# A change to a kernel

A Trainium2 kernel in raw Bass for eight cores. Each change is traced through the code before it is run; then its result is given, and at the end why.

## The inputs

From the reference program:

~~~python
kernel_name = 'mk_adaln_d1_jaxref_r4_85a4fd'
_drawn_inputs = setup_inputs
def setup_inputs(seed: int=0):
    np.random.seed(seed)
    _w = jnp.asarray
    def _L0_attn_setup():
        import jax, jax.numpy as jnp
        import numpy as np
        B, SQ, H = (2, 512, 512)
        NH = 16
        HN = H // NH
        key = jax.random.key(seed)
        ks = jax.random.split(key, 6)
        query = jax.random.normal(ks[0], (B, SQ, H), dtype=jnp.float32)
        k_in = jax.random.normal(ks[1], (B, SQ, H), dtype=jnp.float32)
        v_in = jax.random.normal(ks[2], (B, SQ, H), dtype=jnp.float32)
        Wqkv = jax.random.normal(ks[3], (3 * H, H), dtype=jnp.float32) * (1.0 / np.sqrt(H))
        Wproj = jax.random.normal(ks[4], (H, H), dtype=jnp.float32) * (1.0 / np.sqrt(H))
        bproj = jnp.zeros((H,), dtype=jnp.float32)
        return {'query': query, 'key': k_in, 'value': v_in, 'Wqkv': Wqkv, 'Wproj': Wproj, 'bproj': bproj}
    _L0_attn_in = _L0_attn_setup()
    def _L0_ffn_setup():
        import jax, jax.numpy as jnp
        import numpy as np
        DIM = 512
        HID = 1408
        ZERO_POINT = 128.0
        def _qlinear(x, wq, scale):
            W = (wq.astype(jnp.float32) - ZERO_POINT) * scale[:, None]
            return jnp.einsum('bsd,hd->bsh', x, W)
        key = jax.random.key(seed)
        ks = jax.random.split(key, 7)
        B, S = (4, 512)
        sg = jax.random.uniform(ks[1], (HID,)) * (0.02 / np.sqrt(DIM)) + 0.0001
        su = jax.random.uniform(ks[3], (HID,)) * (0.02 / np.sqrt(DIM)) + 0.0001
        sd = jax.random.uniform(ks[5], (DIM,)) * (0.02 / np.sqrt(HID)) + 0.0001
        return {'x': jax.random.normal(ks[0], (B, S, DIM), dtype=jnp.float32), 'wq_gate': jax.random.randint(ks[2], (HID, DIM), 0, 64, dtype=jnp.int32), 's_gate': sg, 'wq_up': jax.random.randint(ks[4], (HID, DIM), 0, 64, dtype=jnp.int32), 's_up': su, 'wq_down': jax.random.randint(ks[6], (DIM, HID), 0, 64, dtype=jnp.int32), 's_down': sd}
    _L0_ffn_in = _L0_ffn_setup()
    _L0_c = _w((lambda *s: np.random.randn(*s).astype(np.float32) * 0.05)(2, 512))
    _L0_wmod = _w((lambda *s: np.random.randn(*s).astype(np.float32) * 0.05)(512, 6 * 512) * 512 ** (-0.5))
    _d = {'L0_attn_query': _L0_attn_in['query'], 'L0_attn_key': _L0_attn_in['key'], 'L0_attn_value': _L0_attn_in['value'], 'L0_attn_Wqkv': _L0_attn_in['Wqkv'], 'L0_attn_Wproj': _L0_attn_in['Wproj'], 'L0_attn_bproj': _L0_attn_in['bproj'], 'L0_ffn_wq_gate': _L0_ffn_in['wq_gate'], 'L0_ffn_s_gate': _L0_ffn_in['s_gate'], 'L0_ffn_wq_up': _L0_ffn_in['wq_up'], 'L0_ffn_s_up': _L0_ffn_in['s_up'], 'L0_ffn_wq_down': _L0_ffn_in['wq_down'], 'L0_ffn_s_down': _L0_ffn_in['s_down'], 'L0_c': _L0_c, 'L0_wmod': _L0_wmod}
    _x0 = _d['L0_attn_query']
    _d['L0_attn_query'] = jax.random.normal(jax.random.fold_in(jax.random.key(seed), 1), (2, 1024, 512), dtype=_x0.dtype)
    del _x0
    return _d
def setup_inputs(seed=0):
    import zlib
    import numpy as np
    out = dict(_drawn_inputs(seed))
    spreads = {'L0_attn_bproj': (0.0, 0.334)}
    factors = {'L0_attn_Wqkv': 3.369,
     'L0_attn_Wproj': 3.366,
     'L0_ffn_s_gate': 8.0,
     'L0_ffn_s_up': 8.0,
     'L0_ffn_s_down': 8.0}
    for name, (base, spread) in spreads.items():
        noise = np.random.default_rng([zlib.crc32(name.encode()), seed]).standard_normal(out[name].shape)
        drawn = base * np.exp(spread * noise) if base else spread * noise
        out[name] = jnp.asarray(drawn.astype(out[name].dtype))
    for name, factor in factors.items():
        out[name] = (out[name] * factor).astype(out[name].dtype)
    return out
~~~

## The kernel

This version passes the check below. Parts that the changes do not touch are left out, as marked.

~~~python
import numpy as np
import concourse.bass as bass
import concourse.mybir as mybir
from concourse.bass_utils import run_bass_kernel_spmd
FP32 = mybir.dt.float32
FP32R = mybir.dt.float32r
INT32 = mybir.dt.int32
UINT32 = mybir.dt.uint32
ALU = mybir.AluOpType
ACT = mybir.ActivationFunctionType
AX = mybir.AxisListType
CORES = 8
P = 128
B, SEQ, D = 2, 1024, 512
NTOK = B * SEQ
NH, HD = 16, 32
QUARTERS = CORES // B
OWN = SEQ // QUARTERS
OT = OWN // P
KT = D // P
CH_HEADS = NH // B
HG = P // HD
NHG = CH_HEADS // HG
NG = B * NHG
KV = CH_HEADS * HD
HID = 1408
HT = HID // P
BANK = 512
CH = BANK
NCH = NTOK // CH
CT = CH // P
NKT = SEQ // P
NMOD = 6
CA, SA, GA, GB, CB, SB = range(NMOD)
MOD_COLUMNS = (1, 0, 2, 5, 4, 3)
EPS = 1e-5
# ... lines 37 to 40 left out
USES = [("P", 0, CA), ("S", 0, CA), ("P", 0, SA), ("S", 0, SA), ("K", 0, 0), ("K", 0, 1), ("Q", 0, 0), ("V", 0, 0), ("V", 0, 1),
# ... lines 42 to 47 left out
STACK = len(K_ROWS) * HD
ROUNDS = HG * OT * 2
UNITS = NG * NKT
PAIRS = UNITS // 2
PSLOTS = 4
# ... lines 53 to 58 left out
ROUND_ORDER = [(g, h, qt, half) for b in range(B) for half in range(2)
# ... lines 60 to 72 left out
WP_HI_AT = (1, 2, 3, 4)
# ... lines 74 to 76 left out
def build(nc, x, cT, wmod, wq, wk, wv, wproj, bproj, wg, sg, wu, su, wd, sd, out):
    base = (nc.sbuf_base + 31) // 32 * 32
    mark = [base]
    def place(name, shape, dtype, at=None):
# ... lines 81 to 86 left out
    ident, _ = place("ident", [P, P], FP32)
# ... lines 88 to 94 left out
    modcol, _ = place("modcol", [P, NMOD, KT, B], FP32)
    sg_col, _ = place("sg_col", [P, HT], FP32)
    su_col, _ = place("su_col", [P, HT], FP32)
    stats, _ = place("stats", [P, CT, 6], FP32)
    meanvar, _ = place("meanvar", [P, CT, 2], FP32)
    var_eps, _ = place("var_eps", [P, CT], FP32)
    rstd, _ = place("rstd", [P, CT], FP32)
    spare, _ = place("spare", [P, 1], FP32)
    minus_half, _ = place("minus_half", [P, CT], FP32)
# ... lines 104 to 106 left out
    wmax1, _ = place("wmax1", [P, 1], FP32)
    wmax_row, _ = place("wmax_row", [1, P], FP32)
# ... lines 109 to 112 left out
        t, at = place(f"k_stack{b}", [P, NHG, HG, SEQ], FP32R)
        k_stack.append(t), at_kst.append(at)
        t, at = place(f"q_stack{b}", [P, NHG, HG, OWN], FP32R)
# ... lines 116 to 134 left out
    wp_lo, _ = place("wp_lo", [P, NG, D], FP32R, at=early)
    wp_hi, _ = place("wp_hi", [P, NG, D], FP32R)
# ... lines 137 to 141 left out
    ctx, _ = place("ctx", [P, OWN], FP32)
    rden, _ = place("rden", [P, OWN], FP32)
    ctx_hi, _ = place("ctx_hi", [P, 2, OWN], FP32R)
    ctx_lo, _ = place("ctx_lo", [P, 2, OWN], FP32R)
# ... lines 146 to 153 left out
    x1, _ = place("x1", [P, OT, D], FP32, at=at_kst[0] + 4 * HT * D)
    assert HT * D + OT * D <= NHG * HG * SEQ
    hs, _ = place("hs", [P, 2, HT, OWN], FP32R, at=at_kst[1])
    xs, _ = place("xs", [P, 2, KT, OWN], FP32R, at=at_kst[1] + 8 * HT * OWN)
# ... lines 158 to 160 left out
    x2full, _ = place("x2full", [P, KT, OWN], FP32, at=at_v + 16 * OWN)
    xn2, _ = place("xn2", [P, OT, D], FP32, at=at_wmod)
    yy, _ = place("yy", [P, OT, D], FP32, at=at_wmod + 4 * OT * D)
    S = nc.alloc_psum_tensor("S", [P, HG, BANK], FP32)
    M = nc.alloc_psum_tensor("M", [P, 2, BANK], FP32)
    A = nc.alloc_psum_tensor("A", [P, 2, BANK], FP32)
    def sem(name):
        return nc.alloc_semaphore(name)
    c_loaded, small_loaded, own_loaded, wp_loaded, rows_loaded, stored = (sem(n) for n in (
        "c_loaded", "small_loaded", "own_loaded", "wp_loaded", "rows_loaded", "stored"))
    k_restacked = [sem(f"k_restacked{ch}") for ch in range(NCH)]
    q_restacked = [sem(f"q_restacked{b}") for b in range(B)]
    k_copied = [sem(f"k_copied{ch}") for ch in range(NCH)]
    q_copied = [sem(f"q_copied{b}") for b in range(B)]
    x_loaded = [sem(f"x_loaded{i}") for i in range(2)]
    w_loaded = [sem(f"w_loaded{i}") for i in range(3)]
    wmod_loaded = [sem(f"wmod_loaded{i}") for i in range(2)]
    ffn_loaded = [sem(f"ffn_loaded{j}") for j in range(3)]
    consts_ready, selectors_ready, pool_chain, dve_chain, cond_ready = (sem(n) for n in (
        "consts_ready", "selectors_ready", "pool_chain", "dve_chain", "cond_ready"))
    var_ready, rstd_ready, xn_ready, xT_ready = (sem(n) for n in ("var_ready", "rstd_ready", "xn_ready", "xT_ready"))
    hT_hi_ready, hT_full_ready, hT_lo_ready = (sem(n) for n in ("hT_hi_ready", "hT_full_ready", "hT_lo_ready"))
    w_hi_ready, w_lo_ready = ([sem(f"{n}{i}") for i in range(3)] for n in ("w_hi_ready", "w_lo_ready"))
    use_done, part_hi = sem("use_done"), sem("part_hi")
    bank_free = [sem(f"bank_free{i}") for i in range(2)]
    ones_ready, max_ready, max_done, nmax_ready, m_turned, mrow_ready = (sem(n) for n in (
        "ones_ready", "max_ready", "max_done", "nmax_ready", "m_turned", "mrow_ready"))
    scores_ready, exp_done, pair_done, pv_done, den_done = (sem(n) for n in (
# ... lines 189 to 194 stand in the diff
    wmax_reduced, wmax_spread, wide_ready = (sem(n) for n in ("wmax_reduced", "wmax_spread", "wide_ready"))
    x1_ready, var2_ready, rstd2_ready, xn2_ready, x2T_ready, x2_hi, x2_full, x2_lo, x2_hi_late, x2_full_late, x2_lo_late = (sem(n) for n in (
        "x1_ready", "var2_ready", "rstd2_ready", "xn2_ready", "x2T_ready", "x2_hi", "x2_full", "x2_lo", "x2_hi_late", "x2_full_late", "x2_lo_late"))
    gate_done, up_done, silu_done, gated_ready, h_hi, h_lo, h_lo_last, down_done, y_scaled = (sem(n) for n in (
        "gate_done", "up_done", "silu_done", "gated_ready", "h_hi", "h_lo", "h_lo_last", "down_done", "y_scaled"))
    y_ready = [sem(f"y_ready{tt}") for tt in range(OT)]
    def wait(eng, semaphore, value):
        if value > 0:
            eng.wait_ge(semaphore, value)
    KINDS = ("K", "Q", "V")
# ... lines 205 to 214 left out
    def restack_keys(eng, ch, rows, copied=k_restacked):
        wait_evacuated(eng, ("K", ch, NHG - 1))
        at = ch % (NCH // B) * CH
        for row in rows:
            for h in range(HG):
                to = k_stack[ch // (NCH // B)][HD * row:HD * (row + 1), :, h, at:at + CH]
                of = stage[HD * h:HD * (h + 1), :, K_ROWS[row], :]
                eng.dma_start(to.bitcast(FP32), of.bitcast(FP32)).then_inc(copied[ch], 16)
    def restack_queries(eng, b, rows, copied=q_restacked):
        wait_evacuated(eng, ("Q", b * (NCH // B), 0))
        for row in rows:
            for h in range(HG):
                to = q_stack[b][HD * row:HD * (row + 1), :, h, :]
                of = q_stage[HD * h:HD * (h + 1), Q_ROWS[row], :].rearrange("d (g t) -> d g t", g=NHG)
                eng.dma_start(to.bitcast(FP32), of.bitcast(FP32)).then_inc(copied[b], 16)
# ... lines 230 to 238 left out
        return sum(not direct(before) for before in range(j + 1))
# ... lines 240 to 250 left out
        eng.wait_ge(wide_ready, 1)
        is_wide = eng.value_load(wide[0:1, 0:1])
        with eng.If(is_wide == 0):
            program(weights)
        with eng.Else():
            program(wide_weights)
    def if_wide(eng, program):
        eng.wait_ge(wide_ready, 1)
        is_wide = eng.value_load(wide[0:1, 0:1])
        with eng.If(is_wide != 0):
# ... lines 261 to 271 stand in the diff
    def _(sp):
        def load_x(ch):
            wait(sp, xT_ready, (ch - 1) * KT)
            sp.dma_start(xin[:, ch % 2, :, :], x[ch]).then_inc(x_loaded[ch % 2], 16)
        def load_mod(n):
            wait(sp, use_done, USE_AT[next(use for use in USES if use[0] == "P" and use[2] == n - 2)] + 1 if n >= 2 else 0)
            sp.dma_start(wmod_sb[:, n % 2, :, :], wmod[n]).then_inc(wmod_loaded[n % 2], 16)
        def load_w(part):
            sp.dma_start(w_raw[:, part, :, :], (wk, wq, wv)[part]).then_inc(w_loaded[part], 16)
        sp.dma_start(cond_in[:, :, :], cT).then_inc(c_loaded, 16)
# ... lines 282 to 291 left out
        restack_keys(sp, 0, range(2))
        restack_queries(sp, 0, range(1))
        load_x(3)
        restack_keys(sp, 1, range(2))
        load_mod(CB)
        load_mod(SB)
        restack_keys(sp, 2, range(2))
        restack_queries(sp, 1, range(1))
        sp.wait_ge(xT_ready, 3 * KT)
        sp.dma_start(wp_raw[:, :, :], wproj).then_inc(wp_loaded, 16)
        restack_keys(sp, 3, range(2))
        sp.wait_ge(use_done, len(USES))
        sp.dma_start(ffn_raw[0][:, :], wg).then_inc(ffn_loaded[0], 16)
        sp.dma_start(ffn_raw[1][:, :], wu).then_inc(ffn_loaded[1], 16)
        sp.dma_start(bproj_bc[:, :], bproj.rearrange("(o n) -> o n", o=1).broadcast_to([P, D])).then_inc(rows_loaded, 16)
        sp.dma_start(sd_bc[:, :], sd.rearrange("(o n) -> o n", o=1).broadcast_to([P, D])).then_inc(rows_loaded, 16)
# ... lines 308 to 321 stand in the diff
        def mod_partial(n, bank):
            for kt in range(KT):
                rows = slice(HD * kt, HD * (kt + 1))
                mm = pe.matmul(bank[rows, :], cond[:, kt, :], wmod_sb[:, n % 2, kt, :], start=True, stop=True, tile_position=(0, HD * kt))
            return mm
        def mod_sum(n, bank):
            if n in (GA, GB):
                return pe.matmul(bank, own_row[:, :], partial[:, n % 2, :], start=True, stop=True)
            for jt in range(KT):
                mm = pe.matmul(bank[:, jt * B:(jt + 1) * B], partial[:, n % 2, jt * P:(jt + 1) * P], quarter[:, 0:B], start=True, stop=True)
            return mm
        def turn_x(ch, tiles):
            pe.wait_ge(xn_ready, ch + 1)
            for kt in tiles:
                wait(pe, hT_full_ready, (ch - 1) * KT + kt + 1)
                if ch > VECTOR_SPLIT:
                    pe.wait_ge(hT_hi_ready, (ch - 1) * KT + kt + 1)
                for i in range(CT):
                    mm = pe.transpose(S[:, kt, i * P:(i + 1) * P], xin[:, ch % 2, i, kt * P:(kt + 1) * P], ident[:, :])
                mm.then_inc(xT_ready, 1)
# ... lines 342 to 356 left out
        def keys_low(n, rounds):
            _, ch, i = USES[n]
            for kt in range(KT):
                pe.wait_ge(hT_lo_ready, ch * KT + kt + 1)
                mm = pe.matmul(A[:, n % 2, :], w_hi[:, 0, kt, i * P:(i + 1) * P], hT_lo[:, ch % 2, kt, :], start=False, stop=(kt == KT - 1))
# ... lines 362 to 364 left out
        def project(n):
            rounds = list(rounds_in(USES[n]))
            kind, ch, i = USES[n]
            bank, slot = A[:, n % 2, :], ch % 2
            wait(pe, bank_free[n % 2], n // 2)
            if kind == "P":
                pe.wait_ge(wmod_loaded[i % 2], 16 * (i // 2 + 1))
                mm = mod_partial(i, bank)
            elif kind == "S":
                wait_evacuated(pe, next(use for use in USES if use[0] == "P" and use[2] == i))
                mm = mod_sum(i, bank)
            else:
                part = KINDS.index(kind)
# ... lines 378 to 387 left out
                for tile in range(2):
                    for kt in range(KT):
# ... lines 390 to 398 left out
                        mm = three(target, left, right, kt, kt == 0, kt == KT - 1)
                        if tile == 1 and kt == KT - 1:
                            mm.then_inc(use_done, 1)
                        step = tile * KT + kt
# ... lines 403 to 408 left out
        def max_scores(n):
            g, h, qt, half = ROUND_ORDER[n]
# ... lines 411 to 421 left out
        def turn_m(g, rounds):
# ... lines 423 to 425 left out
            for r in range(HG * OT):
                h, qt = r // OT, r % OT
                mm = pe.transpose(M[0:1, r // 4, r % 4 * P:(r % 4 + 1) * P], nmax[:, g % 2, h, qt:qt + 1], ident[:, :])
            mm.then_inc(m_turned, 1)
        def scores(u):
# ... lines 431 to 436 left out
            for h in range(HG):
                mm = pe.matmul(S[:, u % 2 * 2 + h // 2, h % 2 * OWN:(h % 2 + 1) * OWN], k_stack[b][0:STACK + 1, hg, h, kt * P:(kt + 1) * P],
                               q_stack[b][0:STACK + 1, hg, h, :], start=True, stop=True)
            mm.then_inc(scores_ready, 1)
        def pv(u):
# ... lines 442 to 444 left out
            if kt == 0:
                wait(pe, ctx_lo_ready, (g - 1) * OT)
            for h in range(HG):
                at = (hg * HG + h) * HD
                mm = pe.matmul(A[HD * h:HD * (h + 1), g % 2, 0:OWN], v[:, b * NKT + kt, at:at + HD], probs[:, u % PSLOTS, h, :],
                               start=(kt == 0), stop=(kt == NKT - 1), tile_position=(0, HD * h), skip_group_check=True)
            mm.then_inc(pv_done, 1)
        def den(j, tiles=range(2)):
            g = 2 * j // NKT
            if direct(j):
                terms = [probs[:, (2 * j + t) % PSLOTS, :, :] for t in tiles]
# ... lines 456 to 458 left out
            last = 2 * j % NKT == NKT - 2 and tiles[-1] == 1
            for t, term in enumerate(terms):
                for h in range(HG):
                    mm = pe.matmul(A[HD * h:HD * (h + 1), g % 2, OWN:2 * OWN], ones[:, :], term[:, h, :],
                                   start=False, stop=(last and t == len(terms) - 1), tile_position=(0, HD * h), skip_group_check=True)
            if tiles[-1] == 1:
                mm.then_inc(den_done, 1)
        def proj(g):
            if g == 0:
                pe.wait_ge(wp_lo_ready, NG)
                pe.wait_ge(mrow_ready, NG)
            for tt in range(OT):
# ... lines 471 to 477 stand in the diff
        pe.wait_ge(consts_ready, 1)
        keep_clock(24, M[:, 0, 0:P])
        pe.wait_ge(cond_ready, 1)
        pe.wait_ge(selectors_ready, 2)
        pe.wait_ge(x_loaded[0], 16)
        keep_clock(14, M[:, 0, 0:P])
        for ch in range(NCH):
            uses = uses_of(ch)
            for i, use in enumerate(uses):
                project(USE_AT[use])
                if use == ("S", 0, CA):
# ... lines 489 to 491 left out
                if use == ("S", 0, SA):
                    keep_clock(4, M[:, 0, 0:P])
# ... lines 494 to 498 left out
        for u in range(UNITS):
# ... lines 500 to 516 left out
            if u >= 4 and u % 2 == 0:
                den((u - 4) // 2)
            for n in rounds[2:]:
                max_scores(n)
            if u in PROJ_AT:
                proj(PROJ_AT[u])
            if kt == TURN_AT and g + 1 < NG:
                turn_m(g + 1, rounds.start)
        pv(UNITS - 2)
        den(PAIRS - 1, range(1))
        den(PAIRS - 2)
# ... lines 528 to 547 stand in the diff
            if weights is ffn_w:
                pe.wait_ge(wide_conv_ready, 3)
            gate_w, up_w, down_w = weights
            gate_w, up_w = (w[:, :].rearrange("p (t n) -> p t n", t=KT) for w in (gate_w, up_w))
            down_w = down_w[:, :].rearrange("p (t n) -> p t n", t=HT)
            def gate_up(ht, w, bank):
                for h in range(2):
                    for kt in range(KT):
                        mm = pe.matmul(bank, w[:, kt, ht * P:(ht + 1) * P], typed(xs[:, h, kt, :]),
                                       start=(h + kt == 0), stop=(h * kt == KT - 1))
                return mm
            def down(ht, tt, parts=range(2)):
                for h in parts:
                    if ht < HT - 1:
                        pe.wait_ge((h_hi, h_lo)[h], ht + 1)
                    else:
                        pe.wait_ge((h_hi, h_lo_last)[h], (HT, 1)[h])
                    mm = pe.matmul(M[:, tt, :], typed(hs[:, h, ht, tt * P:(tt + 1) * P]), down_w[:, ht, :],
                                   start=(h + ht == 0), stop=(h * ht == HT - 1))
                return mm
            for h, order in enumerate((range(KT), LOW_ORDER)):
                for n, kt in enumerate(order):
                    if kt < KT // 2:
# ... lines 571 to 583 stand in the diff
                gate_up(ht, up_w, up_bank(ht)).then_inc(up_done, 1)
                if ht == 2:
                    pe.wait_ge(conv_ready, 3 * PIECES)
                    pe.wait_ge(x1_ready, 1)
                if ht >= 2:
                    for tt in range(OT):
                        down(ht - 2, tt)
            for tt in range(OT):
                down(HT - 2, tt)
            for tt in range(OT):
                down(HT - 1, tt, (0,))
            for tt in range(OT):
                down(HT - 1, tt, (1,)).then_inc(down_done, 1)
        pe.wait_ge(conv_ready, 2 * PIECES)
        pe.wait_ge(ctx_ready, NG * OT)
# ... lines 599 to 601 left out
    def _(act):
# ... lines 603 to 605 left out
        def high_w(part):
            act.wait_ge(w_loaded[part], 16)
            nc.scalar.activation(w_hi[:, part, :, :], w_raw[:, part, :, :], ACT.Copy).then_inc(w_hi_ready[part], 1)
        def split_x(ch, tiles):
            if ch == 0:
                for n in (CA, SA):
                    wait_evacuated(act, ("S", 0, n))
            wait(act, use_done, USE_AT[("V", ch - 2, 1)] + 1 if ch >= 2 else 0)
            for kt in tiles:
# ... lines 615 to 617 left out
                nc.scalar.activation(hT_full[:, ch % 2, kt, :], S[:, kt, :], ACT.Identity, bias=modcol[:, SA, kt, b:b + 1],
                                     scale=modcol[:, CA, kt, b:b + 1]).then_inc(hT_full_ready, 1)
                if ch < VECTOR_SPLIT:
                    continue
                nc.scalar.activation(hT_hi[:, ch % 2, kt, :], S[:, kt, :], ACT.Identity, bias=modcol[:, SA, kt, b:b + 1],
                                     scale=modcol[:, CA, kt, b:b + 1]).then_inc(hT_hi_ready, 1)
        def evacuate(n):
            kind, ch, i = USES[n]
            bank = A[:, n % 2, :]
# ... lines 627 to 629 left out
            if kind == "P":
                wait(act, use_done, next((USE_AT[u] + 1 for u in USES if u[0] == "S" and u[2] == i - 2), 0))
                wait(act, gates_ready, 1 if i in (CB, SB) else 0)
                nc.scalar.activation(partial[:, i % 2, :], bank, ACT.Copy).then_inc(bank_free[n % 2], 1)
            elif kind in "KQ":
# ... lines 635 to 639 left out
                nc.scalar.activation(staging(USES[n])[:, 0, :], bank, ACT.Copy, scale=NORM if kind == "Q" else 1.0).then_inc(part_hi, 1)
            elif kind == "V":
                at = ch * CT + 2 * i
                nc.scalar.activation(v[:, at:at + 2, :], bank.rearrange("p (t n) -> p t n", t=2), ACT.Copy).then_inc(bank_free[n % 2], 1)
            else:
                nc.scalar.activation(gate_raw[:, i - GA, :], bank, ACT.Copy).then_inc(bank_free[n % 2], 1)
        def copy_m(g):
            act.wait_ge(m_turned, g + 1)
            nc.scalar.activation(q_stack[g // NHG][STACK:STACK + 1, g % NHG, :, :].rearrange("p h t -> p (h t)"),
                                 M[0:1, :, :].rearrange("p h t -> p (h t)"), ACT.Copy).then_inc(mrow_ready, 1)
# ... lines 650 to 656 stand in the diff
            evacuate(USE_AT[use])
        high_w(0)
        split_x(0, range(KT))
        high_w(1)
        high_w(2)
        for ch in range(NCH):
            for use in uses_of(ch)[4 if ch == 0 else 0:]:
                evacuate(USE_AT[use])
                if ch + 1 < NCH:
                    if use == TURN_X[ch]:
# ... lines 667 to 678 left out
        for u in range(UNITS):
            g, kt = u // NKT, u % NKT
            act.wait_ge(scores_ready, u + 1)
            wait(act, pv_done, u - PSLOTS + 1)
# ... lines 683 to 686 left out
                else:
                    act.wait_ge(pair_done, sums_to(j))
            nc.scalar.activation(probs[:, u % PSLOTS, :, :].rearrange("p h t -> p (h t)"),
                                 S[:, u % 2 * 2:u % 2 * 2 + 2, :].rearrange("p h t -> p (h t)"), ACT.Exp).then_inc(exp_done, 1)
            if u in WP_HI_AT:
                part = WP_HI_AT.index(u)
                act.wait_ge(wp_gated, 1)
                nc.scalar.activation(wp_hi[:, part, :], wp_raw[:, part, :], ACT.Copy).then_inc(wp_hi_ready, 1)
            if kt == TURN_AT and g + 1 < NG:
                copy_m(g + 1)
# ... lines 697 to 710 stand in the diff
            if ht < HT:
                act.wait_ge(gate_done, ht + 1)
                wait(act, gated_ready, ht - 1)
                nc.scalar.activation(gsil[:, ht % 2, :], gate_bank(ht), ACT.Silu, scale=sg_col[:, ht:ht + 1]).then_inc(silu_done, 1)
# ... lines 715 to 720 stand in the diff
        def link(instruction):
            links[0] += 1
            instruction.then_inc(dve_chain, 1)
            dve.wait_ge(dve_chain, links[0])
        def stats_x(ch, tiles=range(CT)):
            dve.wait_ge(x_loaded[ch % 2], 16 * (ch // 2 + 1))
            wait(dve, rstd_ready, ch)
            for i in tiles:
                last = nc.vector.bn_stats(stats[:, i, :], xin[:, ch % 2, i, :])
            if tiles[-1] < CT - 1:
                return
            link(last)
            for i in range(CT):
                last = nc.vector.bn_aggr(meanvar[:, i, :], stats[:, i, :])
            last.then_inc(var_ready, 1)
        def norm_x(ch):
            dve.wait_ge(rstd_ready, ch + 1)
            for i in range(CT):
                last = nc.vector.tensor_scalar(xin[:, ch % 2, i, :], xin[:, ch % 2, i, :], meanvar[:, i, 0:1], rstd[:, i:i + 1],
                                               ALU.subtract, ALU.mult)
# ... lines 741 to 744 left out
        def evacuate(n):
            kind, ch, i = USES[n]
            bank = A[:, n % 2, :]
            if kind == "S" and i not in (GA, GB):
                dve.wait_ge(use_done, n + 1)
                copy_columns(i, bank).then_inc(bank_free[n % 2], 1)
            if kind in "KQ":
                to = staging(USES[n])
                dve.wait_ge(part_hi, STAGED.index(USES[n]) + 1)
                nc.vector.scalar_tensor_tensor(to[:, 1, :], bank, NORM if kind == "Q" else 1.0, to[:, 0, :].bitcast(FP32),
                                               ALU.mult, ALU.subtract).then_inc(bank_free[n % 2], 1)
        def take_max(n):
            g, h, qt, half = ROUND_ORDER[n]
            dve.wait_ge(max_ready, n + 1)
            nc.vector.tensor_reduce(half_max[:, g, h, qt, half:half + 1], M[:, n % 2, :], AX.X, ALU.max).then_inc(max_done, 1)
            if n == LAST_ROUND[g]:
                dve.wait_ge(max_done, n + 1)
                wait(dve, m_turned, g - 1)
                nc.vector.tensor_reduce(nmax[:, g % 2, :, :], half_max[:, g, :, :, :], AX.X, ALU.max, negate=True).then_inc(nmax_ready, 1)
        def low_w():
            dve.wait_ge(w_hi_ready[0], 1)
            nc.vector.tensor_tensor(w_lo[:, 0, :, :], w_raw[:, 0, :, :], w_hi[:, 0, :, :].bitcast(FP32), ALU.subtract).then_inc(w_lo_ready[0], 1)
        def split_x(ch):
# ... lines 768 to 772 left out
            for kt in range(KT):
                dve.wait_ge(hT_hi_ready, ch * KT + kt + 1)
                nc.vector.tensor_tensor(hT_lo[:, ch % 2, kt, :], hT_full[:, ch % 2, kt, :], hT_hi[:, ch % 2, kt, :].bitcast(FP32),
                                        ALU.subtract).then_inc(hT_lo_ready, 1)
                if kt + 2 < KT:
                    high(kt + 2)
        def invert(g, half):
            at = slice(half * P, (half + 1) * P)
            dve.wait_ge(den_done, (g + 1) * NKT // 2)
            nc.vector.reciprocal(rden[:, at], A[:, g % 2, OWN + at.start:OWN + at.stop]).then_inc(rden_ready, 1)
        def scale_ctx(g, half):
# ... lines 784 to 795 stand in the diff
            for n in (GA, GB):
                wait_evacuated(dve, ("S", 2, n))
            link(nc.vector.scalar_tensor_tensor(gate_rows, gate_in, -1.0, gate_in, ALU.mult, ALU.max))
        def sign_gates():
            nc.vector.tensor_scalar(gate_rows, gate_rows, GATE_FLOOR, 2.0, ALU.max, ALU.mult)
            nc.vector.tensor_scalar(gate_in, gate_in, 0.0, -0.5, ALU.is_ge, ALU.add).then_inc(gates_sized, 1)
        def scale_rows():
            dve.wait_ge(rows_loaded, 32)
            dve.wait_ge(gates_ready, 1)
            nc.vector.tensor_tensor(sd_bc[:, :], sd_bc[:, :], gates[:, 1, :], ALU.mult)
            nc.vector.tensor_tensor(bproj_bc[:, :], bproj_bc[:, :], gates[:, 0, :], ALU.mult).then_inc(rows_scaled, 1)
        def convert_weights(j, piece):
            at = slice(piece * HT * D // PIECES, (piece + 1) * HT * D // PIECES)
            dve.wait_ge(ffn_loaded[j], 16)
            nc.vector.tensor_scalar(ffn_w_r[j][:, at], ffn_raw[j][:, at].bitcast(UINT32), -ZERO_POINT, None, ALU.add, ALU.max,
                                    accum_out=wmax[:, j, piece:piece + 1]).then_inc(conv_ready, 1)
        def largest_weights():
            dve.wait_ge(conv_ready, 3 * PIECES)
            nc.vector.tensor_reduce(wmax1[:, :], wmax[:, :, :], AX.XY, ALU.max).then_inc(wmax_reduced, 1)
        def find_width():
            dve.wait_ge(wmax_spread, 16)
            link(nc.vector.tensor_reduce(wmax_all[:, :], wmax_row[:, :], AX.X, ALU.max))
            nc.vector.tensor_scalar(wide[:, :], wmax_all[:, :], EXACT_R, None, ALU.is_gt).then_inc(wide_ready, 1)
        def restore_weights():
            for j in range(3):
                dve.wait_ge(ffn_loaded[j], 32)
                nc.vector.tensor_scalar(ffn_w[j][:, :], ffn_raw[j][:, :], -ZERO_POINT, None, ALU.add).then_inc(wide_conv_ready, 1)
# ... lines 823 to 832 left out
        for ch in range(NCH):
            for use in uses_of(ch)[4 if ch == 0 else 0:]:
# ... lines 835 to 845 left out
                if use == ("S", 2, GB):
# ... lines 847 to 849 left out
        for u in range(UNITS):
            g, kt = u // NKT, u % NKT
            for n in rounds_of(u):
                take_max(n)
            if kt in (3, 4) and g >= 1:
                invert(g - 1, kt - 3)
                scale_ctx(g - 1, kt - 3)
            if kt == 6 and g >= 1:
                for half in range(OT):
                    low_ctx(g - 1, half)
            if u == 2 * NKT + 2:
                scale_rows()
# ... lines 862 to 890 stand in the diff
        for ht in range(HT):
            dve.wait_ge(up_done, ht + 1)
            dve.wait_ge(silu_done, ht + 1)
            wait(dve, h_lo, ht - 1)
            nc.vector.scalar_tensor_tensor(gated[:, ht % 2, :], up_bank(ht), su_col[:, ht:ht + 1], gsil[:, ht % 2, :],
                                           ALU.mult, ALU.mult).then_inc(gated_ready, 1)
        dve.wait_ge(h_hi, HT)
        nc.vector.tensor_tensor(hs[:, 1, HT - 1, :], gated[:, (HT - 1) % 2, :], hs[:, 0, HT - 1, :].bitcast(FP32), ALU.subtract).then_inc(h_lo_last, 1)
        dve.wait_ge(x1_ready, 1)
        for tt in range(OT):
# ... lines 901 to 908 stand in the diff
        def link(instruction):
            links[0] += 1
            instruction.then_inc(pool_chain, 1)
            pool.wait_ge(pool_chain, links[0])
        nc.gpsimd.memset(minus_half[:, :], -0.5)
        nc.gpsimd.memset(ones[:, :], 1.0)
        nc.gpsimd.memset(cond[:, :, :], 0.0)
        link(nc.gpsimd.memset(ident[:, :], 0.0))
        nc.gpsimd.affine_select(out=ident[:, :], in_=ident[:, :], compare_op=ALU.not_equal, fill=1.0, base=0,
                                pattern=[[-1, P]], channel_multiplier=1).then_inc(consts_ready, 1)
        def root(tiles, ready):
            link(nc.gpsimd.tensor_scalar(var_eps[:, tiles], meanvar[:, tiles, 1], EPS, None, ALU.add))
            nc.gpsimd.tensor_tensor(rstd[:, tiles], var_eps[:, tiles], minus_half[:, tiles], ALU.pow).then_inc(ready, 1)
        def low_x(ch):
            for kt in range(KT):
# ... lines 924 to 926 left out
                nc.gpsimd.tensor_tensor(hT_lo[:, ch % 2, kt, :], hT_full[:, ch % 2, kt, :], hT_hi[:, ch % 2, kt, :].bitcast(FP32),
                                        ALU.subtract).then_inc(hT_lo_ready, 1)
# ... lines 929 to 934 left out
        for ch in range(NCH):
            pool.wait_ge(var_ready, ch + 1)
            root(slice(0, CT), rstd_ready)
            if ch == 0:
                for part in (1, 2):
                    pool.wait_ge(w_hi_ready[part], 1)
                    nc.gpsimd.tensor_tensor(w_lo[:, part, :, :], w_raw[:, part, :, :], w_hi[:, part, :, :].bitcast(FP32),
                                            ALU.subtract).then_inc(w_lo_ready[part], 1)
# ... lines 943 to 949 left out
        nc.gpsimd.tensor_tensor(gates[:, :, :], gates[:, :, :], gate_raw[:, :, :], ALU.mult).then_inc(gates_ready, 1)
# ... lines 951 to 953 left out
        nc.gpsimd.tensor_tensor(wp_raw[:, :, :], wp_raw[:, :, :], gates[:, 0:1, :].broadcast_to([P, NG, D]), ALU.mult).then_inc(wp_gated, 1)
        pool.wait_ge(wp_gated, 1)
        for g in range(NHG, NG):
            ones_row(g)
        wait_keys(pool, NCH - 1)
        for j in range(PAIRS):
            if not direct(j):
                pool.wait_ge(exp_done, 2 * j + 2)
                wait(pool, den_done, j - 1)
                nc.gpsimd.tensor_tensor(psum2[:, j % 2, :, :], probs[:, 2 * j % PSLOTS, :, :], probs[:, (2 * j + 1) % PSLOTS, :, :],
                                        ALU.add).then_inc(pair_done, 1)
            for part in range(NG):
                if WP_LO_AT[part] == j:
                    pool.wait_ge(wp_hi_ready, part + 1)
                    nc.gpsimd.tensor_tensor(wp_lo[:, part, :], wp_raw[:, part, :], wp_hi[:, part, :].bitcast(FP32), ALU.subtract).then_inc(wp_lo_ready, 1)
            if j == 11:
                pool.wait_ge(own_loaded, 16)
# ... lines 971 to 982 stand in the diff
            nc.gpsimd.tensor_tensor(xs[:, 1, kt, :], x2full[:, kt, :], xs[:, 0, kt, :].bitcast(FP32), ALU.subtract).then_inc(x2_lo, 1)
        for ht in range(HT - 1):
            pool.wait_ge(h_hi, ht + 1)
            nc.gpsimd.tensor_tensor(hs[:, 1, ht, :], gated[:, ht % 2, :], hs[:, 0, ht, :].bitcast(FP32), ALU.subtract).then_inc(h_lo, 1)
        pool.wait_ge(x1_ready, 1)
        pool.wait_ge(y_scaled, 1)
        nc.gpsimd.tensor_tensor(yy[:, 0, :], yy[:, 0, :], x1[:, 0, :], ALU.add).then_inc(y_ready[0], 1)
    block.__exit__(None, None, None)
def split_inputs(a):
    def columns(w, tiles):
        return np.ascontiguousarray(w.reshape(tiles, P, -1).transpose(1, 0, 2))
    x, c = a["L0_attn_query"], a["L0_c"]
    w_heads = a["L0_attn_Wqkv"].reshape(NH, 3, HD, D)
    shared = {
        "wmod": np.ascontiguousarray(np.stack([columns(a["L0_wmod"][:, m * D:(m + 1) * D], KT) for m in MOD_COLUMNS])),
        "bproj": np.ascontiguousarray(a["L0_attn_bproj"]),
        "wg": columns(a["L0_ffn_wq_gate"].T, KT).reshape(P, HT * D),
        "wu": columns(a["L0_ffn_wq_up"].T, KT).reshape(P, HT * D),
        "wd": columns(a["L0_ffn_wq_down"].T, HT).reshape(P, HT * D),
        "sg": np.ascontiguousarray(a["L0_ffn_s_gate"].reshape(HT, P).T),
        "su": np.ascontiguousarray(a["L0_ffn_s_up"].reshape(HT, P).T),
# ... lines 1004 to 1006 left out
    for core in range(CORES):
# ... lines 1008 to 1010 left out
        tokens = np.concatenate([np.concatenate([x[b, own], x[b, :own.start], x[b, own.stop:]]) for b in batches])
# ... lines 1012 to 1014 left out
        for name, part in (("wq", 0), ("wk", 1), ("wv", 2)):
# ... lines 1016 to 1032 left out
    for core in range(CORES):
# ... lines 1034 to 1036 left out
~~~

## The check

Each version is built for the chip and then run in the instruction-level simulator with its race detector on. The run must end, and the outputs must be finite and agree with the reference within bounds. A version can fail by a data race, a semaphore race, a deadlock, NaN or inf, wrong values, a read of memory that it has not written, or a refusal by the build. The simulator fills memory that was never written with NaN and refuses most reads of bytes that still belong to an earlier tile. The race detector takes semaphore waits and drains, with what follows from them, as order. Queue order serves between TensorE's matmuls and transposes, except in the row-tile case below; on another engine it does not order a compute instruction's write after an earlier compute instruction's read, whatever the distance. It also counts as data races, when nothing orders them, two engines on one PSUM bank and 32-partition quadrant, reads included; two matmuls from different row tiles of one tiling mode into one bank and quadrant; and two Pool instructions in which different Q7 cores both read or both write the same 16 partitions, the cores being counted from each operand's start partition. A wait on an engine's compute instruction covers its earlier compute instructions. Most reads of SBUF or PSUM bytes last written under another tensor's name are refused, padding included.

## Change 1, to the kernel above

~~~diff
--- before.py
+++ after.py
@@ -189,6 +189,7 @@
         "scores_ready", "exp_done", "pair_done", "pv_done", "den_done"))
     rden_ready, ctx_ready, ctx_hi_ready, ctx_lo_ready = (sem(n) for n in (
         "rden_ready", "ctx_ready", "ctx_hi_ready", "ctx_lo_ready"))
+    last_lo_ready, x1_in_psum = sem("last_lo_ready"), sem("x1_in_psum")
     wp_gated, wp_hi_ready, wp_lo_ready, proj_ready, gates_sized, gates_ready, residual_ready = (sem(n) for n in (
         "wp_gated", "wp_hi_ready", "wp_lo_ready", "proj_ready", "gates_sized", "gates_ready", "residual_ready"))
     conv_ready, wide_conv_ready, rows_scaled = sem("conv_ready"), sem("wide_conv_ready"), sem("rows_scaled")
@@ -261,11 +262,13 @@
             program()
     columns_done, columns_ready = sem("columns_done"), sem("columns_ready")
     def ctx_home(g):
-        return A[:, g % 2, 0:OWN] if g < NG - 1 else ctx[:, :]
+        return A[:, g % 2, 0:OWN]
+    def turned_x2(kt):
+        return S[:, kt // 2, kt % 2 * OWN:(kt % 2 + 1) * OWN]
     def gate_bank(ht):
-        return A[:, 0, 0:OWN] if ht == 0 else S[:, ht % 2, 0:OWN]
+        return A[:, 0, 0:OWN] if ht == 0 else S[:, ht % 2 * 2, 0:OWN]
     def up_bank(ht):
-        return A[:, 1, 0:OWN] if ht == 0 else S[:, 2 + ht % 2, 0:OWN]
+        return A[:, 1, 0:OWN] if ht == 0 else S[:, ht % 2 * 2 + 1, 0:OWN]
     block = nc.Block()
     block.__enter__()
     @block.sync
@@ -308,14 +311,16 @@
         sp.wait_ge(scores_ready, NHG * NKT)
         sp.dma_start(ffn_raw[2][:, :], wd).then_inc(ffn_loaded[2], 16)
         sp.dma_start(x1[:, :, :], x[0][:, 0:OT, :]).then_inc(own_loaded, 16)
+        sp.wait_ge(wmax_reduced, 1)
+        with nc.allow_non_contiguous_dma("a single column"):
+            sp.dma_start(wmax_row[:, :], wmax1[:, :]).then_inc(wmax_spread, 16)
         def reload_weights():
             sp.wait_ge(conv_ready, 3 * PIECES)
             for j, w in enumerate((wg, wu, wd)):
                 sp.dma_start(ffn_raw[j][:, :], w).then_inc(ffn_loaded[j], 16)
         if_wide(sp, reload_weights)
-        for tt in range(OT):
-            sp.wait_ge(y_ready[tt], 1)
-            sp.dma_start(out[tt * P:(tt + 1) * P, :], yy[:, tt, :]).then_inc(stored, 16)
+        sp.wait_ge(y_ready[0], 1)
+        sp.dma_start(out[0:P, :], yy[:, 0, :]).then_inc(stored, 16)
         sp.wait_ge(stored, 16 * OT)
     @block.tensor
     def _(pe):
@@ -471,7 +476,20 @@
                 pe.wait_ge(ctx_lo_ready, g * OT + tt + 1)
                 tokens = slice(tt * P, (tt + 1) * P)
                 three(M[:, tt, :], [c[:, g % 2, tokens] for c in (ctx_hi, ctx_lo)], [w[:, g, :] for w in (wp_hi, wp_lo)],
-                      g, g == 0, g == NG - 1).then_inc(proj_ready, 1)
+                      g, g == 0, False).then_inc(proj_ready, 1)
+        def add_residual(tt):
+            pe.wait_ge(residual_ready, tt + 1)
+            pe.matmul(M[:, tt, :], ident[:, :], x1[:, tt, :], start=False, stop=False)
+        def last_proj(tt):
+            g, tokens = NG - 1, slice(tt * P, (tt + 1) * P)
+            pe.wait_ge(ctx_hi_ready, g * OT + tt + 1)
+            for w in (wp_hi, wp_lo):
+                pe.matmul(M[:, tt, :], ctx_hi[:, g % 2, tokens], w[:, g, :], start=False, stop=False)
+            if tt == 0:
+                pe.wait_ge(last_lo_ready, 1)
+            else:
+                pe.wait_ge(ctx_lo_ready, g * OT + 1)
+            pe.matmul(M[:, tt, :], ctx_lo[:, g % 2, tokens], wp_hi[:, g, :], start=False, stop=True).then_inc(proj_ready, 1)
         def keep_clock(steps, bank):
             for _ in range(steps):
                 pe.matmul(bank, ident[:, :], ident[:, :], start=True, stop=True)
@@ -528,20 +546,21 @@
         pv(UNITS - 1)
         den(PAIRS - 1, range(1, 2))
         proj(NG - 2)
-        pe.wait_ge(residual_ready, OT)
-        for tt in range(OT):
-            pe.matmul(M[:, tt, :], ident[:, :], x1[:, tt, :], start=False, stop=False)
-        proj(NG - 1)
+        add_residual(0)
+        last_proj(0)
+        add_residual(1)
+        last_proj(1)
         pe.wait_ge(ctx_lo_ready, (NG - 1) * OT)
         pe.wait_ge(exp_done, UNITS)
         for at, n in enumerate((CB, SB)):
             mod_sum(n, A[:, 0, at * KT * B:(at + 1) * KT * B]).then_inc(columns_done, 1)
         keep_clock(CLOCK_STEPS, S[:, 0, 0:P])
-        for tt in range(OT):
-            pe.wait_ge(xn2_ready, tt + 1)
-            for kt in range(KT):
-                mm = pe.transpose(S[:, kt, tt * P:(tt + 1) * P], xn2[:, tt, kt * P:(kt + 1) * P], ident[:, :])
-                mm.then_inc(x2T_ready, 1)
+        for part, (tt, tiles) in enumerate(((0, range(KT)), (1, range(KT // 2)), (1, range(KT // 2, KT)))):
+            pe.wait_ge(xn2_ready, part + 1)
+            for kt in tiles:
+                mm = pe.transpose(turned_x2(kt)[:, tt * P:(tt + 1) * P], xn2[:, tt, kt * P:(kt + 1) * P], ident[:, :])
+                if tt == 1:
+                    mm.then_inc(x2T_ready, 1)
         def ffn(weights):
             def typed(a):
                 return a if weights is ffn_w_r else a.bitcast(FP32)
@@ -571,13 +590,14 @@
                         pe.wait_ge((x2_hi, x2_lo)[h], kt + 1)
                     else:
                         pe.wait_ge((x2_hi_late, x2_lo_late)[h], kt + 1 - KT // 2)
-                    for w, bank, done in ((gate_w, gate_bank(0), gate_done), (up_w, up_bank(0), up_done)):
-                        mm = pe.matmul(bank, w[:, kt, 0:P], typed(xs[:, h, kt, :]), start=(h + n == 0), stop=(h * n == KT - 1))
-                        if h * n == KT - 1:
-                            mm.then_inc(done, 1)
+                    for ht in range(2):
+                        for w, bank, done in ((gate_w, gate_bank(ht), gate_done), (up_w, up_bank(ht), up_done)):
+                            mm = pe.matmul(bank, w[:, kt, ht * P:(ht + 1) * P], typed(xs[:, h, kt, :]), start=(h + n == 0), stop=(h * n == KT - 1))
+                            if h * n == KT - 1:
+                                mm.then_inc(done, 1)
             pe.wait_ge(x2_full, KT // 2)
             pe.wait_ge(x2_full_late, KT // 2)
-            for ht in range(1, HT):
+            for ht in range(2, HT):
                 wait(pe, silu_done, ht - 1)
                 gate_up(ht, gate_w, gate_bank(ht)).then_inc(gate_done, 1)
                 wait(pe, gated_ready, ht - 1)
@@ -650,7 +670,7 @@
         def high_ctx(g):
             for half in range(OT):
                 at = slice(half * P, (half + 1) * P)
-                act.wait_ge(ctx_ready, g * OT + half + 1 if g == NG - 1 else (g + 1) * OT)
+                act.wait_ge(ctx_ready, (g + 1) * OT)
                 wait(act, proj_ready, (g - 1) * OT)
                 nc.scalar.activation(ctx_hi[:, g % 2, at], ctx_home(g)[:, at], ACT.Copy).then_inc(ctx_hi_ready, 1)
         for use in uses_of(0)[:4]:
@@ -697,14 +717,13 @@
             if kt == 5 and g >= 1:
                 high_ctx(g - 1)
         nc.scalar.activation(spare[:, :], ones[:, 0:1], ACT.Silu)
-        high_ctx(NG - 1)
         act.wait_ge(columns_ready, 2)
         for part, ready in ((xs[:, 0, :, :], x2_hi), (x2full, x2_full)):
             for kt in range(KT // 2):
-                act.wait_ge(x2T_ready, KT + kt + 1)
-                nc.scalar.activation(part[:, kt, :], S[:, kt, 0:OWN], ACT.Identity,
+                act.wait_ge(x2T_ready, KT // 2)
+                nc.scalar.activation(part[:, kt, :], turned_x2(kt), ACT.Identity,
                                      bias=modcol[:, SB, kt, 0:1], scale=modcol[:, CB, kt, 0:1]).then_inc(ready, 1)
-        act.wait_ge(xn2_ready, OT)
+        act.wait_ge(xn2_ready, OT + 1)
         nc.scalar.activation(x1[:, :, :], M[:, :, :], ACT.Copy).then_inc(x1_ready, 1)
         act.wait_ge(small_loaded, 32)
         for ht in range(HT + 1):
@@ -715,6 +734,11 @@
             if ht >= 1:
                 act.wait_ge(gated_ready, ht)
                 nc.scalar.activation(hs[:, 0, ht - 1, :], gated[:, (ht - 1) % 2, :], ACT.Copy).then_inc(h_hi, 1)
+            if ht == 3:
+                act.wait_ge(x1_ready, 1)
+                nc.scalar.activation(A[:, 1, :], x1[:, 1, :], ACT.Copy).then_inc(x1_in_psum, 1)
+        act.wait_ge(y_ready[1], 1)
+        act.dma_start(out[P:2 * P, :], yy[:, 1, :]).then_inc(stored, 16)
     @block.vector
     def _(dve):
         links = [0]
@@ -784,12 +808,17 @@
             at = slice(half * P, (half + 1) * P)
             dve.wait_ge(pv_done, (g + 1) * NKT)
             dve.wait_ge(rden_ready, g * OT + half + 1)
-            wait(dve, ctx_hi_ready, g * OT)
-            wait(dve, ctx_lo_ready, g * OT)
             nc.vector.tensor_tensor(ctx_home(g)[:, at], A[:, g % 2, at], rden[:, at], ALU.mult).then_inc(ctx_ready, 1)
+        def last_ctx(half):
+            g, at = NG - 1, slice(half * P, (half + 1) * P)
+            dve.wait_ge(pv_done, UNITS)
+            dve.wait_ge(rden_ready, g * OT + half + 1)
+            dve.wait_ge(proj_ready, (g - 1) * OT)
+            for to, ready in ((ctx_hi[:, g % 2, at], ctx_hi_ready), (ctx[:, at], ctx_ready)):
+                nc.vector.tensor_tensor(to, A[:, g % 2, at], rden[:, at], ALU.mult).then_inc(ready, 1)
         def low_ctx(g, half):
             at = slice(half * P, (half + 1) * P)
-            dve.wait_ge(ctx_hi_ready, g * OT + half + 1 if g == NG - 1 else (g + 1) * OT)
+            dve.wait_ge(ctx_hi_ready, (g + 1) * OT)
             nc.vector.tensor_tensor(ctx_lo[:, g % 2, at], ctx_home(g)[:, at], ctx_hi[:, g % 2, at].bitcast(FP32), ALU.subtract).then_inc(ctx_lo_ready, 1)
         gate_rows, gate_in = (t[:, :, :].rearrange("p g n -> p (g n)") for t in (gates, gate_raw))
         def size_gates():
@@ -862,29 +891,34 @@
             for n in pieces_of(u):
                 convert_weights(n // PIECES, n % PIECES)
         largest_weights()
-        for step, half in ((invert, 0), (scale_ctx, 0), (invert, 1), (low_ctx, 0), (scale_ctx, 1), (low_ctx, 1)):
-            step(NG - 1, half)
         find_width()
+        for half in range(OT):
+            invert(NG - 1, half)
+            last_ctx(half)
+        dve.wait_ge(ctx_ready, NG * OT)
+        nc.vector.tensor_tensor(ctx_lo[:, (NG - 1) % 2, P:OWN], ctx[:, P:OWN], ctx_hi[:, (NG - 1) % 2, P:OWN].bitcast(FP32),
+                                ALU.subtract).then_inc(ctx_lo_ready, 1)
         for tt in range(OT):
             dve.wait_ge(proj_ready, (NG - 1) * OT + tt + 1)
             link(nc.vector.bn_stats(stats[:, tt, :], M[:, tt, :]))
-            nc.vector.bn_aggr(meanvar[:, tt, :], stats[:, tt, :]).then_inc(var2_ready, 1)
-        for tt in range(OT):
+            link(nc.vector.bn_aggr(meanvar[:, tt, :], stats[:, tt, :]))
+            nc.vector.tensor_scalar(var_eps[:, tt:tt + 1], meanvar[:, tt, 1:2], EPS, None, ALU.add).then_inc(var2_ready, 1)
+        for tt, columns in ((0, slice(0, D)), (1, slice(0, D // 2)), (1, slice(D // 2, D))):
             dve.wait_ge(rstd2_ready, tt + 1)
-            nc.vector.tensor_scalar(xn2[:, tt, :], M[:, tt, :], meanvar[:, tt, 0:1], rstd[:, tt:tt + 1],
+            nc.vector.tensor_scalar(xn2[:, tt, columns], M[:, tt, columns], meanvar[:, tt, 0:1], rstd[:, tt:tt + 1],
                                     ALU.subtract, ALU.mult).then_inc(xn2_ready, 1)
         dve.wait_ge(columns_done, 2)
         for at, n in enumerate((CB, SB)):
             copy_columns(n, A[:, 0, at * KT * B:(at + 1) * KT * B]).then_inc(columns_ready, 1)
         dve.wait_ge(columns_ready, 2)
-        for n, kt in enumerate(range(KT // 2, KT)):
-            dve.wait_ge(x2T_ready, KT + kt + 1)
-            nc.vector.tensor_scalar(x2full[:, kt, :], S[:, kt, 0:OWN], modcol[:, CB, kt, 0:1],
-                                    modcol[:, SB, kt, 0:1], ALU.mult, ALU.add).then_inc(x2_full_late, 1)
-            dve.wait_ge(x2_full_late, n + 1)
-            nc.vector.tensor_copy(xs[:, 0, kt, :], x2full[:, kt, :]).then_inc(x2_hi_late, 1)
+        dve.wait_ge(x2T_ready, KT)
+        for part, ready in ((xs[:, 0, :, :], x2_hi_late), (x2full, x2_full_late)):
+            for kt in range(KT // 2, KT):
+                nc.vector.tensor_scalar(part[:, kt, :], turned_x2(kt), modcol[:, CB, kt, 0:1],
+                                        modcol[:, SB, kt, 0:1], ALU.mult, ALU.add).then_inc(ready, 1)
         for n, kt in enumerate(range(KT // 2, KT)):
             dve.wait_ge(x2_hi_late, n + 1)
+            dve.wait_ge(x2_full_late, n + 1)
             nc.vector.tensor_tensor(xs[:, 1, kt, :], x2full[:, kt, :], xs[:, 0, kt, :].bitcast(FP32), ALU.subtract).then_inc(x2_lo_late, 1)
         if_wide(dve, restore_weights)
         dve.wait_ge(small_loaded, 32)
@@ -901,8 +935,8 @@
             dve.wait_ge(down_done, tt + 1)
             nc.vector.tensor_tensor(yy[:, tt, :], M[:, tt, :], sd_bc[:, :], ALU.mult).then_inc(y_scaled, 1)
         dve.wait_ge(y_scaled, OT)
-        for tt in range(1, OT):
-            nc.vector.tensor_tensor(yy[:, tt, :], yy[:, tt, :], x1[:, tt, :], ALU.add).then_inc(y_ready[tt], 1)
+        dve.wait_ge(x1_in_psum, 1)
+        nc.vector.tensor_tensor(yy[:, 1, :], yy[:, 1, :], A[:, 1, :], ALU.add).then_inc(y_ready[1], 1)
     @block.gpsimd
     def _(pool):
         links = [0]
@@ -971,12 +1005,13 @@
                 pool.wait_ge(rows_scaled, 1)
                 for tt in range(OT):
                     nc.gpsimd.tensor_tensor(x1[:, tt, :], x1[:, tt, :], bproj_bc[:, :], ALU.add).then_inc(residual_ready, 1)
-        pool.wait_ge(wmax_reduced, 1)
-        with nc.allow_non_contiguous_dma("a single column"):
-            pool.dma_start(wmax_row[:, :], wmax1[:, :]).then_inc(wmax_spread, 16)
+        pool.wait_ge(ctx_ready, (NG - 1) * OT + 1)
+        pool.wait_ge(ctx_hi_ready, (NG - 1) * OT + 1)
+        nc.gpsimd.tensor_tensor(ctx_lo[:, (NG - 1) % 2, 0:P], ctx[:, 0:P], ctx_hi[:, (NG - 1) % 2, 0:P].bitcast(FP32),
+                                ALU.subtract).then_inc(last_lo_ready, 1)
         for tt in range(OT):
             pool.wait_ge(var2_ready, tt + 1)
-            root(slice(tt, tt + 1), rstd2_ready)
+            nc.gpsimd.tensor_tensor(rstd[:, tt:tt + 1], var_eps[:, tt:tt + 1], minus_half[:, tt:tt + 1], ALU.pow).then_inc(rstd2_ready, 1)
         for kt in range(KT // 2):
             pool.wait_ge(x2_hi, kt + 1)
             pool.wait_ge(x2_full, kt + 1)
~~~

### Trace

1. The hunks, in order.
 - New semaphores `last_lo_ready`, `x1_in_psum`.
 - `ctx_home` is always `A[:, g % 2, 0:OWN]`; `turned_x2` packs two kt per S bank; gate and up move to S banks 0/1 (even ht) and 2/3 (odd).
 - SP takes the `wmax_row` DMA and stores only tile 0.
 - PE: `proj` never stops; `add_residual` and `last_proj` are new; transposes go in three parts; the first FFN loop does ht 0 and 1, and the later loop starts at 2.
 - ACT: `high_ctx(3)` is gone; x2T waits are 2; x1 copy waits `xn2_ready` 3; x1 tile 1 is copied to A bank 1; ACT stores tile 1.
 - DVE: two waits leave `scale_ctx`; `last_ctx`, `var_eps`, split xn2, late x2 written directly, and the final add from PSUM are new.
 - Pool: loses the DMA, gains the ctx_lo half 0 subtraction, and does only the pow.

2. Constants: NHG=2, NG=4, NKT=8, UNITS=32, PAIRS=16, OT=2, KT=4, OWN=256. PSUM is S 4 + M 2 + A 2 = 8 banks.

3. Do the waits removed from `scale_ctx` leave A or rden open? For g=2, PE's `pv` at kt 0 waits `ctx_lo_ready` (g-1)*OT=2, so group 0 has left bank 0. `scale_ctx` waits `pv_done`. For rden, `scale_ctx(g-1)` feeds `ctx_ready`, then ACT `high_ctx`, which waits (g+1)*OT, then `ctx_hi_ready`, on which DVE's `low_ctx` waits before the next `invert`. The write after read is ordered. ACT reads bank g%2 only after both DVE halves, and `low_ctx` reads it only after both ACT halves. No bank conflict.

4. Last group, g=3, bank A1. `invert` waits `den_done` 16. PE issues `den(15, range(1))`, `den(14)`, `pv(31)`, `den(15, range(1,2))`, so count 16 follows all writes to A1. `last_ctx` waits `pv_done` 32, `rden_ready` 7 and 8, and `proj_ready` 4. It writes ctx_hi slot 1, last read by proj(1), whose increments are 3 and 4: covered. Each `tensor_tensor` has one PSUM and one SBUF input, legal on VectorE.

5. Can `ctx_hi_ready` be met by the wrong increment? ACT supplies 1 to 6. DVE waited for 6 in `low_ctx(2)` (kt 6 of group 3) before issuing 7 and 8. The two sources are ordered.

6. ctx_lo slot 1. Pool waits `ctx_ready` 7 and `ctx_hi_ready` 7; DVE's `ctx_ready` increment also carries its knowledge of `proj_ready` 4, so overwriting what proj(1) read is safe. DVE writes columns P:OWN after `ctx_ready` 8, which covers the earlier ctx_hi write; its increment makes `ctx_lo_ready` 7. `last_proj(0)` waits `last_lo_ready` 1 and `last_proj(1)` waits `ctx_lo_ready` g*OT+1=7. Both counts are reachable.

7. M accumulation. proj(0) starts each bank; proj(2), residual and last_proj all use start=False, the last one stop=True. `proj_ready` is 6 after proj(2), then 7 and 8. DVE's `bn_stats` of M0 at 7 can overlap PE in M1, another bank. `residual_ready` tt+1 follows Pool's per-tile increments.

8. Does moving `find_width` make a cycle? DVE `largest_weights` waits `conv_ready`, fed by loads SP issued earlier. Then `wmax_reduced` goes to the SP DMA, `wmax_spread` 16, `find_width`. SP's `if_wide` comes after its DMA. PE needs nothing from DVE's later work before proj(3). No cycle. A plain 4-byte DMA, with no cast, is legal from SP.

9. Norm. DVE links `bn_stats`, then `bn_aggr`, then writes var_eps. The earlier Pool reads of var_eps ended before `rstd_ready` 4, on which DVE waited in `norm_x`. Pool reads after `var2_ready` tt+1 and writes rstd; old DVE readers precede that increment. xn2 increments: 1 is tile 0, 2 is tile 1 columns 0:256, 3 is columns 256:512. PE's parts use kt 0..3, kt 0..1, kt 2..3 at waits 1, 2, 3: matching columns.

10. Transposed x2. kt 0,1 lie in S0 and kt 2,3 in S1. Only tt=1 increments, so 2 means S0 is complete and 4 means S1 is complete. ACT waits 2 and reads S0 while PE may write S1: different banks. DVE waits 4 and reads S1 only. Can a later transpose damage a neighbour's columns? The Trainium skill's PSUM page says first_mm clears written bits, not data, and nothing accumulates here. `exp_done` 32 protects the old scores.

11. Mod columns. `mod_sum` writes A0 after `ctx_lo_ready` 6, when readers of group 2 are done. `copy_columns` raises `columns_ready`, ACT waits 2 before x2_hi, and PE waits x2_hi before gate 0 in A0. A1 for up 0 follows `ctx_ready` 8, waited before the FFN.

12. FFN. The first loop has four groups in A0, A1, S2, S3, each starting at h+n=0 and stopping at h=1, n=3, with increments at the stop. None touches S0 or S1, which ACT and DVE still read. ht=2 takes S0/S1 after `x2_full` 2 and `x2_full_late` 2; x2_hi values were waited too. ht=3 takes S2 after `silu_done` 2 and S3 after `gated_ready` 2. ht=10 takes S0 after 9, which is silu of ht=8. `down(0)` still starts at ht 2, after `x1_ready`, so M is free.

13. Late x2: `xs` hi is written directly, then x2full, each from one PSUM source with [P,1] scalars. The subtraction waits both counters n+1. Both results come from the same expression, so hi plus lo rebuilds x2. Pool's half waits x2_hi and x2_full kt+1.

14. x1. ACT's copy from M waits `xn2_ready` 3, after all DVE reads of M; x1 as a matmul operand was finished by `proj_ready` 8. Without `high_ctx(3)`, does ACT lose an order before overlaying v or k_stack1? `x2T_ready` comes from PE after every pv and score.

15. A1 reuse. At ht=3 ACT has waited `gated_ready` 3, so DVE's read of `up_bank(0)` is over, and PE no longer writes A1 in either branch. The write is fp32, ending in `x1_in_psum`. DVE waits it and `y_scaled` 2, then adds yy (SBUF) and A1 (PSUM): one PSUM input. Tile 0 is added by Pool after `y_scaled` 1.

16. Stores: SP after `y_ready[0]`, ACT after `y_ready[1]`. Both raise `stored`, yet only the total 32 is awaited, which needs both complete.

17. Every changed access closed. The riskiest is ACT's overwrite of A bank 1, closed by `act.wait_ge(gated_ready, ht)` at ht=3; next is the two-engine ctx_lo write, closed by `last_lo_ready` and `ctx_lo_ready` 7. LOW_ORDER and `three` are left out. The forecast is a pass.

Verdict before the run: it passes the check (chance of passing: 90 in 100).

### Result

The version passed the check. It also gave the right result on a Trainium2 chip.

## Why change 1 passed

A near version failed with a data race:

~~~text
RaceCondition: Single-core race (core 0)
READ(xn2_111) without proper synchronization with prior op WRITE(xn2_111) which is DVE instruction #212, but this READ is only synchronized with DVE instructions through #211.
Prior Instruction I-2869 : DVE TensorScalarPtr out=[dt.float32@xn2_111_set+512:[[1024, 128], [1, 256]]] in=[dt.float32@M_set+512:[[1024, 128], [1, 256]], dt.float32@meanvar_55_set+2:[[8, 128], [1, 1]], dt.float32@rstd_57_set+1:[[4, 128], [1, 1]]] op0=AluOpType.subtract reverse0=False op1=AluOpType.mult reverse1=False apply_transpose=False is_tensor_scalar_addr=False is_scalar_tensor_tensor=False is_tensor_tensor_scan=False negate_second_output=False  update:S[xn2_ready]++1
[cut]
~~~

From that version to this one:

~~~diff
--- before.py
+++ after.py
@@ -556,6 +556,6 @@
             mod_sum(n, A[:, 0, at * KT * B:(at + 1) * KT * B]).then_inc(columns_done, 1)
         keep_clock(CLOCK_STEPS, S[:, 0, 0:P])
-        for tt, tiles in ((0, range(KT)), (1, range(KT // 2)), (1, range(KT // 2, KT))):
-            pe.wait_ge(xn2_ready, tt + tiles[-1] // 2 if tt else 1)
+        for part, (tt, tiles) in enumerate(((0, range(KT)), (1, range(KT // 2)), (1, range(KT // 2, KT)))):
+            pe.wait_ge(xn2_ready, part + 1)
             for kt in tiles:
                 mm = pe.transpose(turned_x2(kt)[:, tt * P:(tt + 1) * P], xn2[:, tt, kt * P:(kt + 1) * P], ident[:, :])
~~~

The near version broke in the handoff of `xn2` from DVE to PE. DVE now writes it in three pieces, ((0, 0:512), (1, 0:256), (1, 256:512)), and each raises `xn2_ready` by one. PE reads it in three matching parts.

`pe.wait_ge(xn2_ready, part + 1)` gives waits of 1, 2 and 3, so each transpose follows the write of its own columns.

The near version waited for `tt + tiles[-1] // 2 if tt else 1`. That gives 1, then 1 + 1 // 2 = 1, then 1 + 3 // 2 = 2, so both tile 1 parts were one count short. Its message names the write to `xn2` at offset 512 with 256 columns, which is tile 1, columns 0:256. The read was ordered only through DVE #211 while the write was #212. That fits the second part, where kt 0 and 1 were read after count 1. The third part was short in the same way, but the message does not show it.

The deciding rule comes from the message and the stated check: a read on another engine needs a wait that covers the write. ACT's copy of `M` into `x1` waits for `OT + 1` = 3, so it follows all three DVE reads of `M`.

The trace in hindsight. The forecast was right. Step 9 decided it: it matched increments 1, 2 and 3 to columns 0:512, 0:256 and 256:512 and to waits 1, 2 and 3. The pass settles for this version the open points of order in the simulator: the two engines filling `ctx_lo`, A bank 1 reused for `x1`, and the `x1` copy. It also settles that the left-out `LOW_ORDER` and `three`, on which step 17 did not lean, hide no fault that the check sees. The right result on the chip is reported separately. Step 17 ranked the A bank 1 overwrite as the riskiest access; the near version broke at the `xn2` waits instead.

To carry over. When a change splits one producer write into several pieces that raise one semaphore, list the count after each piece and evaluate every consumer's wait expression for each part, including waits on other engines such as ACT's `OT + 1`.
